# Reordering of the attention set-up: projection groups, PSUM bank assignment, engine split, and where the layernorm statistics and b2 scaling run

A Trainium2 kernel in raw Bass, reviewed for correctness before it was run.

## The reference

~~~python
import numpy as np
import jax
import jax.numpy as jnp
def _softmax(x, axis=-1):
    return jax.nn.softmax(x, axis=axis)
def _gelu(x):
    return jax.nn.gelu(x, approximate=True)
def _silu(x):
    return jax.nn.silu(x)
def _sigmoid(x):
    return jax.nn.sigmoid(x)
def _layernorm(x, axis=-1, eps=1e-05):
    m = jnp.mean(x, axis=axis, keepdims=True)
    v = jnp.var(x, axis=axis, keepdims=True)
    return (x - m) / jnp.sqrt(v + eps)
def _scatter_add(tgt, idx, src, axis=0):
    return tgt.at[idx].add(src)
def _segment_sum(src, seg, n):
    return jax.ops.segment_sum(src, seg, n)
kernel_name = 'mk_flamingo_gated_d1_seqx_r8_78bc29'
def setup_inputs(seed: int=0):
    np.random.seed(seed)
    _w = jnp.asarray
    def _rec_inputs():
        import jax
        import jax.numpy as jnp
        _rk = jax.random.key(seed)
        x = -0.000125 + 0.9999 * jax.random.normal(jax.random.fold_in(_rk, 1), (4, 512, 128), jnp.float32)
        _lenS = 512 - jax.random.randint(jax.random.fold_in(_rk, 7), (4,), 0, max(1, 512 // 4) + 1, jnp.int32)
        _lenS2 = 77 - jax.random.randint(jax.random.fold_in(_rk, 8), (4,), 0, max(1, 77 // 4) + 1, jnp.int32)
        _ctx_768P = jax.random.normal(jax.random.fold_in(_rk, 11), (4, 16, 96), jnp.float32)
        _ctx_768c = jax.random.dirichlet(jax.random.fold_in(_rk, 511), 0.3 * jnp.ones((16,), jnp.float32), (4, 77))
        _ctx_768t = jnp.einsum('bsk,bkd->bsd', _ctx_768c, _ctx_768P)
        _ctx_768t = _ctx_768t * jax.lax.rsqrt(jnp.mean(jnp.square(_ctx_768t)) + 1e-12) * 0.953939
        ctx_768 = 0.00272024 + 0.999456 * (_ctx_768t + 0.3 * jax.random.normal(jax.random.fold_in(_rk, 611), (4, 77, 96), jnp.float32))
        _g = jax.random.normal(jax.random.fold_in(_rk, 9001), (2, 1), jnp.float32)
        _g = jnp.sign(_g) * jnp.maximum(jnp.abs(_g), 1.0) + (_g == 0) * 1.0
        g_xattn = _g[0]
        g_ffn = _g[1]
        return (x, ctx_768, g_xattn, g_ffn)
    x, ctx_768, g_xattn, g_ffn = _rec_inputs()
    def _L0_xattn_setup():
        import jax, jax.numpy as jnp
        import numpy as np
        QUERY_DIM = 128
        CONTEXT_DIM = 96
        HEADS = 8
        DIM_HEAD = 64
        INNER = HEADS * DIM_HEAD
        key = jax.random.key(seed)
        ks = jax.random.split(key, 7)
        B, S, L = (8, 512, 77)
        x = jax.random.normal(ks[0], (B, S, QUERY_DIM), dtype=jnp.float32)
        context = jax.random.normal(ks[1], (B, L, CONTEXT_DIM), dtype=jnp.float32)
        Wq = jax.random.normal(ks[2], (QUERY_DIM, INNER), dtype=jnp.float32) * QUERY_DIM ** (-0.5)
        Wk = jax.random.normal(ks[3], (CONTEXT_DIM, INNER), dtype=jnp.float32) * CONTEXT_DIM ** (-0.5)
        Wv = jax.random.normal(ks[4], (CONTEXT_DIM, INNER), dtype=jnp.float32) * CONTEXT_DIM ** (-0.5)
        Wo = jax.random.normal(ks[5], (INNER, QUERY_DIM), dtype=jnp.float32) * INNER ** (-0.5)
        bo = jax.random.normal(ks[6], (QUERY_DIM,), dtype=jnp.float32) * 0.01
        return {'x': x, 'context': context, 'Wq': Wq, 'Wk': Wk, 'Wv': Wv, 'Wo': Wo, 'bo': bo}
    _L0_xattn_all = _L0_xattn_setup()
    _L0_xattn_in = {k: v for k, v in _L0_xattn_all.items() if k in ('Wq', 'Wk', 'Wv', 'Wo', 'bo')}
    del _L0_xattn_all
    def _L0_ffn_setup():
        import jax, jax.numpy as jnp
        import numpy as np
        B, S, D, E, F = (2, 256, 128, 8, 512)
        key = jax.random.key(seed)
        ks = jax.random.split(key, 4)
        return {'hidden_states': jax.random.normal(ks[0], (B, S, D), dtype=jnp.float32), 'Wr': jax.random.normal(ks[1], (D, E), dtype=jnp.float32) * (1.0 / np.sqrt(D)), 'W1': jax.random.normal(ks[2], (E, D, F), dtype=jnp.float32) * (1.0 / np.sqrt(D)), 'b1': jnp.zeros((E, F), dtype=jnp.float32), 'W2': jax.random.normal(ks[3], (E, F, D), dtype=jnp.float32) * (1.0 / np.sqrt(F)), 'b2': jnp.zeros((E, D), dtype=jnp.float32)}
    _L0_ffn_all = _L0_ffn_setup()
    _L0_ffn_in = {k: v for k, v in _L0_ffn_all.items() if k in ('Wr', 'W1', 'b1', 'W2', 'b2')}
    del _L0_ffn_all
    return {'x': x, 'ctx_768': ctx_768, 'g_xattn': g_xattn, 'g_ffn': g_ffn, 'L0_xattn_Wq': _L0_xattn_in['Wq'], 'L0_xattn_Wk': _L0_xattn_in['Wk'], 'L0_xattn_Wv': _L0_xattn_in['Wv'], 'L0_xattn_Wo': _L0_xattn_in['Wo'], 'L0_xattn_bo': _L0_xattn_in['bo'], 'L0_ffn_Wr': _L0_ffn_in['Wr'], 'L0_ffn_W1': _L0_ffn_in['W1'], 'L0_ffn_b1': _L0_ffn_in['b1'], 'L0_ffn_W2': _L0_ffn_in['W2'], 'L0_ffn_b2': _L0_ffn_in['b2']}
def reference(x, ctx_768, g_xattn, g_ffn, L0_xattn_Wq, L0_xattn_Wk, L0_xattn_Wv, L0_xattn_Wo, L0_xattn_bo, L0_ffn_Wr, L0_ffn_W1, L0_ffn_b1, L0_ffn_W2, L0_ffn_b2):
    import jax
    import jax.numpy as jnp
    def _L0_xattn_ref(x, context, Wq, Wk, Wv, Wo, bo):
        import jax, jax.numpy as jnp
        import numpy as np
        QUERY_DIM = 128
        CONTEXT_DIM = 96
        HEADS = 8
        DIM_HEAD = 64
        INNER = HEADS * DIM_HEAD
        B, S, _ = x.shape
        L = context.shape[1]
        scale = DIM_HEAD ** (-0.5)
        q = (x @ Wq).reshape(B, S, HEADS, DIM_HEAD).transpose(0, 2, 1, 3)
        k = (context @ Wk).reshape(B, L, HEADS, DIM_HEAD).transpose(0, 2, 1, 3)
        v = (context @ Wv).reshape(B, L, HEADS, DIM_HEAD).transpose(0, 2, 1, 3)
        attn = jnp.einsum('bhsd,bhld->bhsl', q, k) * scale
        attn = jax.nn.softmax(attn, axis=-1)
        out = jnp.einsum('bhsl,bhld->bhsd', attn, v)
        out = out.transpose(0, 2, 1, 3).reshape(B, S, INNER)
        return out @ Wo + bo
    def _L0_ffn_ref(hidden_states, Wr, W1, b1, W2, b2):
        import jax, jax.numpy as jnp
        import numpy as np
        B, S, D, E, F = (2, 256, 128, 8, 512)
        b, s, d = hidden_states.shape
        e = Wr.shape[1]
        x = hidden_states.reshape(b * s, d)
        router_logits = x @ Wr
        router_probs = jax.nn.softmax(router_logits, axis=-1)
        expert_idx = jnp.argmax(router_probs, axis=-1)
        p_max = jnp.max(router_probs, axis=-1, keepdims=True)
        def expert_mlp(w1, bb1, w2, bb2):
            h = jax.nn.gelu(x @ w1 + bb1, approximate=False)
            return h @ w2 + bb2
        outs = jax.vmap(expert_mlp)(W1, b1, W2, b2)
        onehot = jax.nn.one_hot(expert_idx, e, dtype=x.dtype)
        next_states = jnp.einsum('te,etd->td', onehot, outs)
        out = p_max * next_states
        return out.reshape(b, s, d)
    x = x + jnp.tanh(g_xattn[0]) * _L0_xattn_ref(_layernorm(x, axis=-1), ctx_768, L0_xattn_Wq, L0_xattn_Wk, L0_xattn_Wv, L0_xattn_Wo, L0_xattn_bo)
    x = x + jnp.tanh(g_ffn[0]) * _L0_ffn_ref(_layernorm(x, axis=-1), L0_ffn_Wr, L0_ffn_W1, L0_ffn_b1, L0_ffn_W2, L0_ffn_b2)
    return x
_drawn_inputs = setup_inputs
def setup_inputs(seed=0):
    import zlib
    import numpy as np
    out = dict(_drawn_inputs(seed))
    spreads = {'L0_ffn_b1': (0.0, 0.354), 'L0_ffn_b2': (0.0, 0.1)}
    factors = {'L0_xattn_bo': 3.489}
    for name, (base, spread) in spreads.items():
        noise = np.random.default_rng([zlib.crc32(name.encode()), seed]).standard_normal(out[name].shape)
        drawn = base * np.exp(spread * noise) if base else spread * noise
        out[name] = jnp.asarray(drawn.astype(out[name].dtype))
    for name, factor in factors.items():
        out[name] = (out[name] * factor).astype(out[name].dtype)
    return out
~~~

## The kernel before

This version passed the check below.

Parts that the change does not touch are left out, as marked.

~~~python
from contextlib import ExitStack
import concourse.bass as bass
from concourse import mybir
F32 = mybir.dt.float32
BF16 = mybir.dt.bfloat16
I32 = mybir.dt.int32
ALU = mybir.AluOpType
ACT = mybir.ActivationFunctionType
AX = mybir.AxisListType.X
P = 128
EPS = 1e-5
def flamingo_block(nc, x, ctx_t, g_xattn, g_ffn, Wq_t, Wk_t, Wv_t, Wo, bo, Wr, W1b1, W2, b2, out):
    B, S, D = x.shape
    C, _, L = ctx_t.shape
    INNER = Wq_t.shape[0]
    DH = 64
    H = INNER // DH
    E, F, _ = W2.shape
    assert W1b1.shape == (E, P, F + F // P)
    T = B * S // P
    NPAIR = T // 2
    PAIRS_PER_BATCH = S // P // 2
    HC = INNER // P
    HPC = P // DH
    FC = F // P
    HL = H * L
    HALF = HL // 2
    NCH = -(-HL // P)
    LASTC = HL - (NCH - 1) * P
    BL = B * L
    SCALE = float(DH) ** -0.5
    NTOK = B * S
    REGION = NTOK
    NJ = T + E - 1
    ROW = D + 4
    MEAN, RSTD, GATE, TOKEN = D, D + 1, D + 2, D + 3
    NW = 6
    DROP = float(2 * NTOK)
    assert D == P and HPC == 2 and HC * D == 512 and LASTC < P
    x_rows = x.rearrange("b s d -> (b s) d")
    out_rows = out.rearrange("b s d -> (b s) d")
    x_tiles = x_rows.rearrange("(t p) d -> p t d", p=P)
    scratch = nc.dram_tensor("expert_rows", [E * REGION, ROW], F32, kind="Internal").ap()
    with ExitStack() as es:
        def sb(name, shape, dt=F32):
            return es.enter_context(nc.sbuf_tensor(name, shape, dt))
        def sem(name):
            return es.enter_context(nc.semaphore(name))
        ctxT = sb("ctxT", [C, BL])
        wqT = sb("wqT", [P, HC, P])
        wkT = sb("wkT", [P, HC, C])
        wvT = sb("wvT", [P, HC, C])
        wo_sb = sb("wo_sb", [P, HC, D])
        qk = sb("qk", [C, H, D])
        vo = sb("vo", [C, H, D])
        A = sb("A", [P, B * HL])
        vwT = sb("vwT", [P, B, HL])
        vw = sb("vw", [P, B, NCH, D])
        wr_sb = sb("wr_sb", [P, E])
        w2_sb = sb("w2_sb", [P, E * FC * D])
# ... lines 61 to 137 left out
        BOUNDED = "the plan keeps every tile inside its expert's region and experts between 0 and E - 1"
        bank = es.enter_context(nc.psum_tensor("bank", [P, 8, 512], F32))
        PT0, PT1, ATT, MISC = 4, 5, 6, 7
        ctx_in, wq_in, wk_in, wv_in, wo_in = (sem(n) for n in ("ctx_in", "wq_in", "wk_in", "wv_in", "wo_in"))
        x_in = [sem(f"x_in{b}") for b in range(B)]
# ... lines 143 to 152 left out
        stats1_ready, mv1_ready, var1_ready, rstd1_ready = sems("stats1_ready", "mv1_ready", "var1_ready", "rstd1_ready")
        xn_ready, xT_ready, xnT_ready = sems("xn_ready", "xT_ready", "xnT_ready")
        scores_ready, max_ready, exp_ready = sem2("scores_ready"), sem2("max_ready"), sem2("exp_ready")
        rsum_ready, probs_ready = sem2("rsum_ready"), sem2("probs_ready")
        pT_ready, probsT_ready = sem2("pT_ready"), sem2("probsT_ready")
        attn_ready, resid_ready, stats2_ready = sem2("attn_ready"), sem2("resid_ready"), sem2("stats2_ready")
        mv2_ready, var2_ready, rstd2_ready, stats_in_rows, xn2_ready, x2T_ready, xn2T_ready = sems(
            "mv2_ready", "var2_ready", "rstd2_ready", "stats_in_rows", "xn2_ready", "x2T_ready", "xn2T_ready")
        logits_ready, neg_lmax_ready, below_ready, marks_ready, first_ready, onehot_ready = sems(
            "logits_ready", "neg_lmax_ready", "below_ready", "marks_ready", "first_ready", "onehot_ready")
        running_ready, lexp_ready = sem2("running_ready"), sem("lexp_ready")
        lsum_ready, gate_ready = sems("lsum_ready", "gate_ready")
        rank_ready, rank_read = sems("rank_ready", "rank_read")
        payload_ready = sem2("payload_ready")
        scattered = sem2("scattered")
        cnt_ready, plan_step = sem("cnt_ready"), sem("plan_step")
        erows_in, w1_in = semk("erows_in"), semk("w1_in")
        exn_ready, exT_psum, exT_ready = semk("exn_ready"), semk("exT_psum"), semk("exT_ready")
        h_ready, hbias_ready, hid_ready = semk("h_ready"), semk("hbias_ready"), semk("hid_ready")
        y_ready, ybias_ready, eout_ready, stored = semk("y_ready"), semk("ybias_ready"), semk("eout_ready"), semk("stored")
        HPH = H // 2
        start_groups = [("qk", 0, 0, "dve"), ("qk", 1, 1, "act"), ("A", (0, 0), 2, "dve"), ("A", (0, 1), 3, "act"),
                        ("vo", 0, PT0, "dve"), ("vo", 1, PT1, "dve"), ("vwT", (0, 0), ATT, "dve"), ("vwT", (0, 1), MISC, "dve"),
                        ("A", (1, 0), PT0, "dve"), ("A", (1, 1), PT1, "dve"), ("vw", 0, ATT, "dve"), ("vw_last", (0, 1), MISC, "dve")]
        late_groups = [("A", (b, half), (ATT, MISC)[half], ("dve", "act")[half]) for b in range(2, B) for half in range(2)]
        late_groups += [("vwT", (b, half), (PT0, PT1, ATT, MISC)[(2 * b + half) % 4], ("dve", "act")[half])
                        for b in range(1, B) for half in range(2)]
        late_groups += [("vw", b, (PT0, PT1, ATT, MISC)[b], ("dve", "act")[b % 2]) for b in range(1, B)]
        late_groups += [("vw_last", (1, B), PT0, "dve")]
        groups = start_groups + late_groups
        QK, X0, X1, LATE = 0, 4, 6, len(start_groups)
        LATE_PT = LATE + 2 * (B - 2)
        def emptied(eng, n):
            who = groups[n][3]
            count = sum(1 for g in groups[:n + 1] if g[3] == who)
            eng.wait_ge(setup_act if who == "act" else setup_dve, count)
        def group(what, index):
            return next(n for n, g in enumerate(groups) if g[:2] == (what, index))
        def last_in_bank(b, before):
            return max((n for n, g in enumerate(groups[:before]) if g[2] == b), default=None)
        def empty(eng, src_bank, what, i):
            act = eng is nc.scalar
            def copy(dst, src, scale=None):
                if act:
                    return nc.scalar.activation(dst, src, ACT.Copy, scale=1.0 if scale is None else scale)
                if scale is None:
                    return nc.vector.tensor_copy(dst, src)
                return nc.vector.tensor_scalar(dst, src, scale, None, ALU.mult)
            if what == "qk":
                return copy(qk[:, i * HC:(i + 1) * HC, :].rearrange("c h d -> c (h d)"), bank[0:C, src_bank, :], SCALE)
            if what == "vo":
                return copy(vo[:, i * HC:(i + 1) * HC, :].rearrange("c h d -> c (h d)"), bank[0:C, src_bank, :], tg[0:C, 0:1])
            if what == "A":
                b, half = i
                return copy(A[:, b * HL + half * HALF:b * HL + (half + 1) * HALF], bank[:, src_bank, 0:HALF])
            if what == "vwT":
                b, half = i
                return copy(vwT[:, b, half * HALF:(half + 1) * HALF], bank[:, src_bank, 0:HALF])
            if what == "vw":
                return copy(vw[:, i, 0:NCH - 1, :].rearrange("p c d -> p (c d)"), bank[:, src_bank, :])
            lo, hi = i
            return copy(vw[0:LASTC, lo:hi, NCH - 1, :],
                        bank[0:LASTC, src_bank, 0:(hi - lo) * D].rearrange("p (b d) -> p b d", b=hi - lo))
        def fixed_wait(eng):
            eng.wait_ge(consts, 1)
        def one(t, lo=0, hi=D):
            return lambda tensor: tensor[:, bass.ds(t, 1), lo:hi].rearrange("p o d -> p (o d)")
        LOOP = (4, NPAIR - 2)
# ... lines 221 to 227 left out
        def runs(j, lag=0, ahead=0):
            return not isinstance(j, int) or (j >= lag and j + ahead < NPAIR)
        def normalise_x(dve, p, first=False):
            if not first:
                dve.wait_ge(xT_ready, p)
            for i in range(2):
# ... lines 234 to 236 left out
        def copy_xT(dve, p):
            dve.wait_ge(xT_ready, p + 1)
            nc.vector.tensor_copy(xnT[:, :, :].rearrange("p i k -> p (i k)"), bank[:, MISC, 0:2 * P]).then_inc(xnT_ready, 1)
        def head_max(dve, p, s):
            dve.wait_ge(scores_ready[s], p + 1)
# ... lines 242 to 247 left out
        def residual(dve, p, s):
            dve.wait_ge(attn_ready[s], p + 1)
            nc.vector.tensor_tensor(one(2 * p + s)(rows), bank[:, ATT, 0:D], one(2 * p + s)(x_sb), ALU.add)\
                .then_inc(resid_ready[s], 1)
        def residual_stats(dve, p, s):
# ... lines 253 to 268 left out
        def copy_x2T(dve, r):
            dve.wait_ge(x2T_ready, r + 1)
            nc.vector.tensor_copy(xn2T[:, :, :].rearrange("p i k -> p (i k)"), bank[:, MISC, 0:2 * P]).then_inc(xn2T_ready, 1)
        def by_expert(v):
            return v.unsqueeze(1).to_broadcast([P, 2, E])
# ... lines 274 to 296 left out
        def count_tokens(dve, r, i):
            dve.wait_ge(running_ready[0], r + 1) if i else dve.wait_ge(onehot_ready, r + 1)
            nc.vector.tensor_tensor(one(2 * r + i + 1, 0, E)(running), one(2 * r + i, 0, E)(running),
                                    onehot[:, i, :], ALU.add).then_inc(running_ready[i], 1)
        def own_rank(dve, r, b=MISC):
            dve.wait_ge(rank_ready, r + 1)
            nc.vector.tensor_tensor(place[:, :, :], bank[:, b, 0:2 * E].rearrange("p (i e) -> p i e", i=2),
# ... lines 304 to 336 left out
        TB = S // P
        X_RANGES = ((0, TB), (TB, 2 * TB), (2 * TB, T))
        block = es.enter_context(nc.Block())
        @block.sync
        def _(sp):
# ... lines 342 to 353 left out
            sp.wait_ge(bo4_ready, 1)
            sp.dma_start(vw[LASTC:LASTC + 1, :, NCH - 1, :], bo4[:, :, :]).then_inc(bias_row_in, 16)
            sp.dma_start(w2_sb[:, :].rearrange("p (e c d) -> p e c d", e=E, c=FC),
                         W2.rearrange("e (c p) d -> p e c d", p=P)).then_inc(w2_in, 16)
# ... lines 358 to 390 left out
        def _(pool):
# ... lines 392 to 433 left out
            def scatter(i, placed):
                fixed_wait(pool)
                pool.wait_ge(payload_ready[i], placed)
                nc.gpsimd.indirect_dma_start(scratch, bass.IndirectOffsetOnAxis(place_i[:, i:i + 1], 0),
                                             payload[:, i, :], None,
                                             bounds_check=E * REGION - 1, oob_is_err=False)\
                    .then_inc(scattered[i], 16)
            def pair(j, placed):
                normalise(j, 0)
                if runs(j, lag=3):
                    scatter(0, placed)
                normalise(j, 1)
                if runs(j, lag=1):
                    invert_std(j - 1)
                if runs(j, lag=3):
                    scatter(1, placed)
                if isinstance(j, int) and j < 1:
                    invert_std_x(2)
                    pool.wait_ge(b2_in, 16)
                    pool.wait_ge(tanh_ready, 1)
                    nc.gpsimd.tensor_tensor(b2_bc[:, :], b2_bc[:, :], tg[:, 1:2].to_broadcast([P, E * D]), ALU.mult)\
                        .then_inc(b2_scaled, 1)
            invert_std_x(0)
            invert_std_x(1)
            pool.wait_ge(pads_out, 16 * E)
            for j in range(LOOP[0]):
                pair(j, j - 2)
            with pool.Fori(LOOP[0] - 2, LOOP[1] - 2) as placed:
                pair(placed + 2, placed)
            pair(NPAIR - 2, NPAIR - 4)
            pair(NPAIR - 1, NPAIR - 3)
            scatter(0, NPAIR - 2)
            scatter(1, NPAIR - 2)
            invert_std(NPAIR - 1)
            for placed in (NPAIR - 1, NPAIR):
                for i in range(2):
                    scatter(i, placed)
# ... lines 471 to 481 left out
            for k in range(NW):
                pool.wait_ge(stored[k], 16 * len(range(k, NJ, NW)))
        @block.scalar
        def _(act):
            act.dma_start(wqT[:, :, :], Wq_t.rearrange("(c p) d -> p c d", p=P)).then_inc(wq_in, 16)
            act.dma_start(gates[:, 0:1], g_xattn.rearrange("(o g) -> o g", o=1).partition_broadcast(P)).then_inc(gates_in, 16)
            act.dma_start(gates[:, 1:2], g_ffn.rearrange("(o g) -> o g", o=1).partition_broadcast(P)).then_inc(gates_in, 16)
            act.dma_start(bo_row[:, :], bo.rearrange("(o d) -> o d", o=1)).then_inc(bo_in, 16)
            act.dma_start(wr_sb[:, :], Wr).then_inc(wr_in, 16)
            act.wait_ge(gates_in, 32)
            nc.scalar.activation(tg[:, :], gates[:, :], ACT.Tanh).then_inc(tanh_ready, 1)
            def exps(p, s):
                act.wait_ge(max_ready[s], p + 1)
                if not (isinstance(p, int) and p < 1):
                    act.wait_ge(pT_ready[s], p)
                for h in range(H):
                    src = bank[:, 2 * s + h // (H // 2), (h % (H // 2)) * L:(h % (H // 2) + 1) * L]
# ... lines 499 to 501 left out
            def copy_probsT(p, s):
                act.wait_ge(pT_ready[s], p + 1)
                nc.scalar.activation(probsT[:, s, 0:NCH - 1, :].rearrange("p c k -> p (c k)"),
                                     bank[:, PT0, :], ACT.Copy)
                nc.scalar.activation(probsT[0:LASTC + 1, s, NCH - 1, :], bank[0:LASTC + 1, PT1, 0:P], ACT.Copy)\
                    .then_inc(probsT_ready[s], 1)
            def router_exps(r):
                act.wait_ge(below_ready, r + 1)
                if not (isinstance(r, int) and r < 1):
                    act.wait_ge(lsum_ready, r)
                nc.scalar.activation(lexp[:, :, :].rearrange("p i e -> p (i e)"),
                                     below_max[:, :, :].rearrange("p i e -> p (i e)"), ACT.Exp).then_inc(lexp_ready, 1)
            def pair(j):
# ... lines 515 to 520 left out
                copy_probsT(j, 1)
                if isinstance(j, int) and j < 1:
                    empty_groups(LATE, len(groups))
            def empty_groups(lo, hi):
                for n in range(lo, hi):
                    what, i, b, who = groups[n]
                    if who == "act":
                        act.wait_ge(setup_ready, n + 1)
                        empty(nc.scalar, b, what, i).then_inc(setup_act, 1)
            empty_groups(0, LATE)
            exps(0, 0)
            pairs(act, pair)
            router_exps(NPAIR - 2)
            router_exps(NPAIR - 1)
            nc.scalar.activation(gelu_warm[:, :], ident[:, 0:1], ACT.Gelu)
            def copy_rowsT(k, uses):
                act.wait_ge(exT_psum[k], uses)
                if k < 2 and isinstance(uses, int) and uses < 2:
                    pass
                else:
                    act.wait_ge(h_ready[(k - 2) % NW], uses - (k < 2))
                nc.scalar.activation(exT[:, k % 2, :], bank[:, k % 2, 0:P], ACT.Copy).then_inc(exT_ready[k], 1)
            def gelu(k, uses):
                act.wait_ge(hbias_ready[k], uses)
                if not (k < 2 and isinstance(uses, int) and uses < 2):
                    act.wait_ge(y_ready[(k - 2) % NW], uses - (k < 2))
                nc.scalar.activation(hid[:, k % 2, :, :].rearrange("p c k -> p (c k)"),
                                     hbias[:, k % 2, :, :].rearrange("p c k -> p (c k)"), ACT.Gelu)\
# ... lines 549 to 559 left out
        def _(pe):
            def setup(lo, hi):
                for n in range(lo, hi):
                    what, i, b, _ = groups[n]
                    if (prev := last_in_bank(b, n)) is not None:
                        emptied(pe, prev)
                    if what in ("qk", "vo"):
                        pe.wait_ge(wk_in if what == "qk" else wv_in, 16)
                        pe.wait_ge(wq_in if what == "qk" else wo_in, 16)
                        w, m = (wkT, wqT) if what == "qk" else (wvT, wo_sb)
                        at = i * DH
# ... lines 571 to 573 left out
                    elif what in ("A", "vwT"):
                        w = qk if what == "A" else vo
                        batch, half = i
                        for side in range(HPC):
                            emptied(pe, group("qk" if what == "A" else "vo", side))
                        pe.wait_ge(ctx_in, 16)
                        for n_head in range(HPH):
                            h = half * HPH + n_head
                            step = nc.tensor.matmul(bank[:, b, n_head * L:(n_head + 1) * L], w[:, h % HPC * HC + h // HPC, :],
                                                    ctxT[:, batch * L:(batch + 1) * L], start=True, stop=True)
                    elif what == "vw":
                        for half in range(2):
                            emptied(pe, group("vwT", (i, half)))
                        for c in range(NCH - 1):
                            step = nc.tensor.transpose(bank[:, b, c * P:(c + 1) * P], vwT[:, i, c * P:(c + 1) * P], ident[:, :])
                    else:
                        lo, hi = i
                        for k in range(lo, hi):
                            step = nc.tensor.transpose(bank[0:LASTC, b, (k - lo) * P:(k - lo + 1) * P], vwT[:, k, (NCH - 1) * P:HL],
                                                       ident[:, :])
                    step.then_inc(setup_ready, 1)
            def transpose_x(p, guard=None):
# ... lines 596 to 598 left out
                for i in range(2):
                    step = nc.tensor.transpose(bank[:, MISC, i * P:(i + 1) * P], xn[:, i, :], ident[:, :])
                step.then_inc(xT_ready, 1)
            def scores(p, s):
                pe.wait_ge(xnT_ready, p + 1)
                if not (isinstance(p, int) and p < 1):
                    pe.wait_ge(exp_ready[s], p)
                if isinstance(p, int) and s == 0 and p % PAIRS_PER_BATCH == 0:
                    for half in range(2):
                        emptied(pe, group("A", (p // PAIRS_PER_BATCH, half)))
                for half in range(2):
                    step = nc.tensor.matmul(bank[:, 2 * s + half, 0:HALF], xnT[:, s, :],
                                            A[:, bass.ds(p // PAIRS_PER_BATCH * HL + half * HALF, HALF)],
                                            start=True, stop=True)
                step.then_inc(scores_ready[s], 1)
            def transpose_probs(p, s):
                pe.wait_ge(probs_ready[s], p + 1)
                if isinstance(p, int) and p < 2 and s == 0:
                    emptied(pe, last_in_bank(PT0, (LATE, len(groups))[p]))
                    emptied(pe, last_in_bank(PT1, (LATE, len(groups))[p]))
                if not (isinstance(p, int) and p < 1 and s == 0):
                    pe.wait_ge(probsT_ready[1 - s], p + s)
                for c in range(NCH - 1):
                    nc.tensor.transpose(bank[:, PT0, c * P:(c + 1) * P], probs[:, s, c * P:(c + 1) * P], ident[:, :])
                nc.tensor.transpose(bank[0:LASTC + 1, PT1, 0:P], probs[:, s, (NCH - 1) * P:HL + 1], ident[:, :])\
                    .then_inc(pT_ready[s], 1)
            def attend(p, s):
                pe.wait_ge(probsT_ready[s], p + 1)
                if isinstance(p, int) and p < 1 and s == 0:
                    pe.wait_ge(bias_row_in, 16)
                    emptied(pe, last_in_bank(ATT, len(groups)))
                    emptied(pe, group("vw_last", (0, 1)))
                else:
                    pe.wait_ge(resid_ready[1 - s], p + s)
                if isinstance(p, int) and p == PAIRS_PER_BATCH and s == 0:
                    for n in range(LATE, len(groups)):
                        emptied(pe, n)
                for c in range(NCH):
                    k = P if c < NCH - 1 else LASTC + 1
                    step = nc.tensor.matmul(bank[:, ATT, 0:D], probsT[0:k, s, c, :],
                                            vw[0:k, bass.ds(p // PAIRS_PER_BATCH, 1), c, :].rearrange("p o d -> p (o d)"),
                                            start=c == 0, stop=c == NCH - 1)
                step.then_inc(attn_ready[s], 1)
            def transpose_x2(r, guard):
                pe.wait_ge(xn2_ready, r + 1)
                pe.wait_ge(*guard)
                for i in range(2):
                    step = nc.tensor.transpose(bank[:, MISC, i * P:(i + 1) * P], xn2[:, i, :], ident[:, :])
                step.then_inc(x2T_ready, 1)
            def router(r):
                pe.wait_ge(xn2T_ready, r + 1)
                pe.wait_ge(wr_in, 16)
                for i in range(2):
                    step = nc.tensor.matmul(bank[:, MISC, i * E:(i + 1) * E], xn2T[:, i, :], wr_sb[:, :], start=True, stop=True)
                step.then_inc(logits_ready, 1)
            def ranks(r, b=MISC):
                pe.wait_ge(onehot_ready, r + 1)
                pe.wait_ge(running_ready[0], r + 1)
                nc.tensor.matmul(bank[:, b, 0:2 * E], tri[:, :], onehot[:, :, :].rearrange("p i e -> p (i e)"),
                                 start=True, stop=False)
                nc.tensor.matmul(bank[:, b, 0:2 * E], ones_bf[:, :], region_at[:, :].unsqueeze(1).to_broadcast([P, 2, E]),
                                 start=False, stop=False)
                nc.tensor.matmul(bank[:, b, 0:2 * E], ones_bf[:, :],
                                 running[:, bass.ds(2 * r, 2), :].rearrange("p i e -> p (i e)"),
                                 start=False, stop=True).then_inc(rank_ready, 1)
            def pair(j):
                if runs(j, ahead=1):
                    scores(j + 1, 0)
                if runs(j, lag=2):
                    transpose_x2(j - 2, (rank_read, j - 2) if runs(j, lag=3) else (xnT_ready, j + 2))
                transpose_probs(j, 0)
                if runs(j, lag=1):
                    attend(j - 1, 1)
                if runs(j, lag=2):
                    router(j - 2)
                if runs(j, ahead=1):
                    scores(j + 1, 1)
                if runs(j, ahead=2):
                    if isinstance(j, int) and j < 1:
                        emptied(pe, last_in_bank(MISC, LATE))
                    transpose_x(j + 2, (below_ready, j - 1) if runs(j, lag=2) else (xnT_ready, j + 2))
                transpose_probs(j, 1)
                if isinstance(j, int) and j < 1:
                    pe.wait_ge(xnT_ready, 3)
                    setup(LATE, LATE_PT)
                    pe.wait_ge(probsT_ready[1], 1)
                    setup(LATE_PT, len(groups))
                attend(j, 0)
                if runs(j, lag=2):
                    if runs(j, ahead=2):
                        pe.wait_ge(xnT_ready, j + 3)
                    ranks(j - 2)
            def warm_up(n):
                for _ in range(n):
                    nc.tensor.matmul(bank[:, 0, :], ones_bf[:, :], ones_bf[:, :].unsqueeze(1).to_broadcast([P, 4, P]),
                                     start=True, stop=True)
            pe.wait_ge(memsets, 1)
            warm_up(14)
            pe.wait_ge(consts, CONSTS)
            setup(QK, X0)
            transpose_x(0)
            setup(X0, X0 + 1)
            for n in range(X0):
                emptied(pe, n)
            scores(0, 0)
            scores(0, 1)
            setup(X0 + 1, X1)
            transpose_x(1, (xnT_ready, 1))
            pe.wait_ge(xnT_ready, 2)
            setup(X1, LATE)
            pairs(pe, pair)
            r = NPAIR - 1
            transpose_x2(r - 1, (rank_read, r - 1))
            attend(r, 1)
            router(r - 1)
            transpose_x2(r, (below_ready, r))
            ranks(r - 1, PT0)
            router(r)
            ranks(r)
            pe.wait_ge(running_ready[1], NPAIR)
            nc.tensor.matmul(bank[:, PT1, 0:E], ones_bf[:, :], running[:, T, :], start=True, stop=True).then_inc(cnt_ready, 1)
            warm_up(25)
            def transpose_rows(k, uses):
                pe.wait_ge(exn_ready[k], uses)
                if not (k < 2 and isinstance(uses, int) and uses < 2):
                    pe.wait_ge(exT_ready[(k - 2) % NW], uses - (k < 2))
                nc.tensor.transpose(bank[:, k % 2, 0:P], exn[:, k % 2, :], ident[:, :]).then_inc(exT_psum[k], 1)
            def hidden(k, uses):
                pe.wait_ge(exT_ready[k], uses)
                pe.wait_ge(w1_in[k], 16 * uses)
                if not (k < 2 and isinstance(uses, int) and uses < 2):
                    pe.wait_ge(hbias_ready[(k - 2) % NW], uses - (k < 2))
                for c in range(FC):
# ... lines 732 to 734 left out
            def outputs(k, uses, w2_at):
                pe.wait_ge(hid_ready[k], uses)
                if not (k < 2 and isinstance(uses, int) and uses < 2):
                    pe.wait_ge(ybias_ready[(k - 2) % NW], uses - (k < 2))
                for c in range(FC):
# ... lines 740 to 755 left out
        def _(dve):
            def statistics(t):
                nc.vector.bn_stats(stats1[:, t, :], x_sb[:, t, :]).then_inc(stats1_ready, 1)
            def aggregate(n):
                lo, hi = X_RANGES[n]
                for t in range(lo, hi):
                    dve.wait_ge(stats1_ready, t + 1)
                    nc.vector.bn_aggr(mv1[:, t, :], stats1[:, t, :]).then_inc(mv1_ready, 1)
                dve.wait_ge(mv1_ready, hi)
                nc.vector.tensor_scalar(rstd1[:, lo:hi].unsqueeze(2), mv1[:, lo:hi, 1:2], EPS, None, ALU.add)\
                    .then_inc(var1_ready, 1)
            def empty_group(g):
                dve.wait_ge(setup_ready, g + 1)
                empty(nc.vector, groups[g][2], *groups[g][:2]).then_inc(setup_dve, 1)
            def batch_statistics(b):
                dve.wait_ge(x_in[b], 16)
                for t in range(b * TB, (b + 1) * TB):
                    statistics(t)
            batch_statistics(0)
            aggregate(0)
            empty_group(group("qk", 0))
            dve.wait_ge(rstd1_ready, 1)
            normalise_x(dve, 0, True)
            empty_group(group("A", (0, 0)))
            copy_xT(dve, 0)
            normalise_x(dve, 1)
            batch_statistics(1)
            head_max(dve, 0, 0)
            empty_group(group("vo", 0))
            head_max(dve, 0, 1)
            aggregate(1)
            empty_group(group("vo", 1))
            copy_xT(dve, 1)
            dve.wait_ge(bo_in, 16)
            dve.wait_ge(tanh_ready, 1)
            nc.vector.tensor_scalar(bo4[:, :, :], bo_row[:, :].unsqueeze(1).to_broadcast([1, B, D]), tg[0:1, 0:1],
                                    None, ALU.mult).then_inc(bo4_ready, 1)
            for g in range(X1, LATE):
                empty_group(g)
                if g == X1 + 2:
                    invert_sums(dve, 0, 0)
            dve.wait_ge(consts, CONSTS)
            def pair(j):
                if isinstance(j, int) and j < 1:
                    invert_sums(dve, j, 1)
                if runs(j, lag=1):
                    residual(dve, j - 1, 0)
                if runs(j, lag=3):
                    own_rank(dve, j - 3)
                if runs(j, lag=1):
                    residual_stats(dve, j - 1, 0)
                if runs(j, lag=3):
                    sum_exps(dve, j - 3)
                if runs(j, ahead=1):
                    head_max(dve, j + 1, 0)
                if runs(j, lag=3):
                    gate(dve, j - 3)
                    send_payload(dve, j - 3, 0)
                if not (isinstance(j, int) and j < 1):
                    invert_sums(dve, j, 1)
                if runs(j, lag=2):
                    copy_x2T(dve, j - 2)
                if runs(j, ahead=2):
                    if isinstance(j, int) and j + 2 in (PAIRS_PER_BATCH, 2 * PAIRS_PER_BATCH):
                        dve.wait_ge(rstd1_ready, (j + 2) // PAIRS_PER_BATCH + 1)
                    normalise_x(dve, j + 2)
                if runs(j, lag=3):
                    send_payload(dve, j - 3, 1)
                if runs(j, lag=1):
                    residual(dve, j - 1, 1)
                if runs(j, lag=2):
                    max_logit(dve, j - 2)
                if runs(j, lag=1):
                    residual_stats(dve, j - 1, 1)
                if runs(j, lag=2):
                    subtract_max(dve, j - 2)
                if runs(j, lag=1):
                    aggregate_x2(dve, j - 1)
                if runs(j, lag=2):
                    mark_maxima(dve, j - 2)
                if runs(j, ahead=1):
                    head_max(dve, j + 1, 1)
                if runs(j, lag=2):
                    first_maximum(dve, j - 2)
                if runs(j, ahead=2):
                    copy_xT(dve, j + 2)
                if isinstance(j, int) and j < 1:
                    for g in range(LATE, len(groups)):
                        if groups[g][3] == "dve":
                            empty_group(g)
                        if g - LATE in (0, 2):
                            batch_statistics(2 + (g - LATE) // 2)
                    aggregate(2)
                if runs(j, ahead=1):
                    invert_sums(dve, j + 1, 0)
                if runs(j, lag=2):
                    mark_expert(dve, j - 2)
                    count_tokens(dve, j - 2, 0)
                    count_tokens(dve, j - 2, 1)
                if runs(j, lag=1):
                    normalise_x2(dve, j - 1)
            pairs(dve, pair)
            r = NPAIR - 1
            residual(dve, r, 0)
            own_rank(dve, r - 2)
            residual_stats(dve, r, 0)
            sum_exps(dve, r - 2)
            copy_x2T(dve, r - 1)
            gate(dve, r - 2)
            for i in range(2):
                send_payload(dve, r - 2, i)
# ... lines 867 to 877 left out
            copy_x2T(dve, r)
            own_rank(dve, r - 1, PT0)
            sum_exps(dve, r - 1)
            gate(dve, r - 1)
# ... lines 882 to 900 left out
            dve.wait_ge(cnt_ready, 1)
            plan(nc.vector.tensor_tensor(above[:, :, :], bank[:, PT1, 0:E].unsqueeze(2).to_broadcast([P, E, T]),
                                         tile_edge[:, :].unsqueeze(1).to_broadcast([P, E, T]), ALU.is_gt))
            plan(nc.vector.tensor_copy(cnt[:, :], bank[:, PT1, 0:E]))
            send_payload(dve, r, 1)
            need()
# ... lines 907 to 923 left out
            plan(nc.vector.tensor_scalar(where_i[:, 1, :], expert, float(P), None, ALU.mult))
            assert steps[0] == EXPERTS_PLANNED
            plan(nc.vector.tensor_scalar(last_start[:, :], count_change, first_free[:, :], 0.0, ALU.add, ALU.max))
            plan(nc.vector.tensor_tensor(wanted[:, :], tile_row[:, :], first_row, ALU.subtract))
# ... lines 928 to 930 left out
            plan(nc.vector.scalar_tensor_tensor(where_i[:, 0, :], expert, float(REGION), start[:, :], ALU.mult, ALU.add))
            assert steps[0] == ROWS_PLANNED
            plan(nc.vector.tensor_scalar(w2_at_i[:, :], expert, float(FC * D), None, ALU.mult))
            plan(nc.vector.tensor_scalar(b2_at_i[:, :], expert, float(D), None, ALU.mult))
# ... lines 935 to 985 left out
EXPERTS_PLANNED = 12
ROWS_PLANNED = 16
PLAN_STEPS = 23
CONSTS = 14
_INS = ['x', 'ctx_t', 'g_xattn', 'g_ffn', 'Wq_t', 'Wk_t', 'Wv_t', 'L0_xattn_Wo', 'L0_xattn_bo',
        'L0_ffn_Wr', 'W1b1', 'L0_ffn_W2', 'L0_ffn_b2']
_OUTS = [((4, 512, 128), 'float32')]
def kernel(**inputs):
# ... lines 994 to 1006 left out
    for name in _INS:
        a = _np.ascontiguousarray(laid[name])
        arrays[f"in_{name}_dram"] = a
        args.append(nc.dram_tensor(f"in_{name}_dram", a.shape, _mybir.dt.from_np(a.dtype), kind="ExternalInput").ap())
    for i, (shape, dtype) in enumerate(_OUTS):
        dt = _mybir.dt.from_np(_np.dtype(dtype))
        args.append(nc.dram_tensor(f"out_{i}_dram", shape, dt, kind="ExternalOutput").ap())
# ... lines 1014 to 1018 left out
~~~

## The change

The change shortens the start-up phase before the paired loop. The value/output product groups move ahead of the score matrices, with one half emptied by the scalar engine, and banks are reassigned so that the MISC bank stays free for the transposes of x. The score matrices of batches 2 and 3 are built inside pair 0, between the score and probability work, and are all emptied by the vector engine. Statistics for the later batches move earlier on the vector engine, and the b2 scaling on the pool engine moves from pair 0 to pair 1.

~~~diff
--- before.py
+++ after.py
@@ -35,9 +35,9 @@
     ROW = D + 4
     MEAN, RSTD, GATE, TOKEN = D, D + 1, D + 2, D + 3
     NW = 6
     DROP = float(2 * NTOK)
-    assert D == P and HPC == 2 and HC * D == 512 and LASTC < P
+    assert B == 4 and D == P and HPC == 2 and HC * D == 512 and LASTC < P
     x_rows = x.rearrange("b s d -> (b s) d")
     out_rows = out.rearrange("b s d -> (b s) d")
     x_tiles = x_rows.rearrange("(t p) d -> p t d", p=P)
     scratch = nc.dram_tensor("expert_rows", [E * REGION, ROW], F32, kind="Internal").ap()
@@ -170,18 +170,18 @@
         exn_ready, exT_psum, exT_ready = semk("exn_ready"), semk("exT_psum"), semk("exT_ready")
         h_ready, hbias_ready, hid_ready = semk("h_ready"), semk("hbias_ready"), semk("hid_ready")
         y_ready, ybias_ready, eout_ready, stored = semk("y_ready"), semk("ybias_ready"), semk("eout_ready"), semk("stored")
         HPH = H // 2
-        start_groups = [("qk", 0, 0, "dve"), ("qk", 1, 1, "act"), ("A", (0, 0), 2, "dve"), ("A", (0, 1), 3, "act"),
-                        ("vo", 0, PT0, "dve"), ("vo", 1, PT1, "dve"), ("vwT", (0, 0), ATT, "dve"), ("vwT", (0, 1), MISC, "dve"),
-                        ("A", (1, 0), PT0, "dve"), ("A", (1, 1), PT1, "dve"), ("vw", 0, ATT, "dve"), ("vw_last", (0, 1), MISC, "dve")]
-        late_groups = [("A", (b, half), (ATT, MISC)[half], ("dve", "act")[half]) for b in range(2, B) for half in range(2)]
+        start_groups = [("qk", 0, 0, "dve"), ("qk", 1, 1, "act"), ("vo", 0, PT0, "dve"), ("vo", 1, PT1, "act"),
+                        ("A", (0, 0), 2, "dve"), ("A", (0, 1), 3, "act"), ("vwT", (0, 0), PT0, "dve"), ("vwT", (0, 1), PT1, "dve"),
+                        ("A", (1, 0), ATT, "dve"), ("A", (1, 1), PT0, "dve"), ("vw", 0, PT1, "dve"), ("vw_last", (0, 1), ATT, "dve")]
+        late_groups = [("A", (b, half), (ATT, MISC)[half], "dve") for b in range(2, B) for half in range(2)]
         late_groups += [("vwT", (b, half), (PT0, PT1, ATT, MISC)[(2 * b + half) % 4], ("dve", "act")[half])
                         for b in range(1, B) for half in range(2)]
         late_groups += [("vw", b, (PT0, PT1, ATT, MISC)[b], ("dve", "act")[b % 2]) for b in range(1, B)]
         late_groups += [("vw_last", (1, B), PT0, "dve")]
         groups = start_groups + late_groups
-        QK, X0, X1, LATE = 0, 4, 6, len(start_groups)
+        X0, X1, LATE = 6, 8, len(start_groups)
         LATE_PT = LATE + 2 * (B - 2)
         def emptied(eng, n):
             who = groups[n][3]
             count = sum(1 for g in groups[:n + 1] if g[3] == who)
@@ -448,8 +448,9 @@
                 if runs(j, lag=3):
                     scatter(1, placed)
                 if isinstance(j, int) and j < 1:
                     invert_std_x(2)
+                if isinstance(j, int) and j == 1:
                     pool.wait_ge(b2_in, 16)
                     pool.wait_ge(tanh_ready, 1)
                     nc.gpsimd.tensor_tensor(b2_bc[:, :], b2_bc[:, :], tg[:, 1:2].to_broadcast([P, E * D]), ALU.mult)\
                         .then_inc(b2_scaled, 1)
@@ -661,27 +662,31 @@
                 nc.tensor.matmul(bank[:, b, 0:2 * E], ones_bf[:, :],
                                  running[:, bass.ds(2 * r, 2), :].rearrange("p i e -> p (i e)"),
                                  start=False, stop=True).then_inc(rank_ready, 1)
             def pair(j):
+                first = isinstance(j, int) and j < 1
                 if runs(j, ahead=1):
                     scores(j + 1, 0)
+                if first:
+                    setup(LATE, LATE + 2)
                 if runs(j, lag=2):
                     transpose_x2(j - 2, (rank_read, j - 2) if runs(j, lag=3) else (xnT_ready, j + 2))
                 transpose_probs(j, 0)
+                if first:
+                    setup(LATE + 2, LATE_PT)
                 if runs(j, lag=1):
                     attend(j - 1, 1)
                 if runs(j, lag=2):
                     router(j - 2)
                 if runs(j, ahead=1):
                     scores(j + 1, 1)
                 if runs(j, ahead=2):
-                    if isinstance(j, int) and j < 1:
-                        emptied(pe, last_in_bank(MISC, LATE))
+                    if first:
+                        emptied(pe, last_in_bank(MISC, LATE_PT))
                     transpose_x(j + 2, (below_ready, j - 1) if runs(j, lag=2) else (xnT_ready, j + 2))
                 transpose_probs(j, 1)
-                if isinstance(j, int) and j < 1:
+                if first:
                     pe.wait_ge(xnT_ready, 3)
-                    setup(LATE, LATE_PT)
                     pe.wait_ge(probsT_ready[1], 1)
                     setup(LATE_PT, len(groups))
                 attend(j, 0)
                 if runs(j, lag=2):
@@ -694,18 +699,16 @@
                                      start=True, stop=True)
             pe.wait_ge(memsets, 1)
             warm_up(14)
             pe.wait_ge(consts, CONSTS)
-            setup(QK, X0)
+            setup(0, X0)
             transpose_x(0)
-            setup(X0, X0 + 1)
+            setup(X0, X1)
             for n in range(X0):
                 emptied(pe, n)
             scores(0, 0)
             scores(0, 1)
-            setup(X0 + 1, X1)
             transpose_x(1, (xnT_ready, 1))
-            pe.wait_ge(xnT_ready, 2)
             setup(X1, LATE)
             pairs(pe, pair)
             r = NPAIR - 1
             transpose_x2(r - 1, (rank_read, r - 1))
@@ -775,29 +778,35 @@
             aggregate(0)
             empty_group(group("qk", 0))
             dve.wait_ge(rstd1_ready, 1)
             normalise_x(dve, 0, True)
+            empty_group(group("vo", 0))
+            batch_statistics(1)
             empty_group(group("A", (0, 0)))
             copy_xT(dve, 0)
             normalise_x(dve, 1)
-            batch_statistics(1)
+            for half in range(2):
+                empty_group(group("vwT", (0, half)))
             head_max(dve, 0, 0)
-            empty_group(group("vo", 0))
+            aggregate(1)
             head_max(dve, 0, 1)
-            aggregate(1)
-            empty_group(group("vo", 1))
             copy_xT(dve, 1)
+            batch_statistics(2)
             dve.wait_ge(bo_in, 16)
             dve.wait_ge(tanh_ready, 1)
             nc.vector.tensor_scalar(bo4[:, :, :], bo_row[:, :].unsqueeze(1).to_broadcast([1, B, D]), tg[0:1, 0:1],
                                     None, ALU.mult).then_inc(bo4_ready, 1)
             for g in range(X1, LATE):
                 empty_group(g)
-                if g == X1 + 2:
+                if g == X1 + 1:
+                    batch_statistics(3)
                     invert_sums(dve, 0, 0)
+            aggregate(2)
             dve.wait_ge(consts, CONSTS)
             def pair(j):
                 if isinstance(j, int) and j < 1:
+                    empty_group(LATE)
+                    empty_group(LATE + 1)
                     invert_sums(dve, j, 1)
                 if runs(j, lag=1):
                     residual(dve, j - 1, 0)
                 if runs(j, lag=3):
@@ -807,8 +816,11 @@
                 if runs(j, lag=3):
                     sum_exps(dve, j - 3)
                 if runs(j, ahead=1):
                     head_max(dve, j + 1, 0)
+                if isinstance(j, int) and j < 1:
+                    for g in range(LATE + 2, LATE_PT):
+                        empty_group(g)
                 if runs(j, lag=3):
                     gate(dve, j - 3)
                     send_payload(dve, j - 3, 0)
                 if not (isinstance(j, int) and j < 1):
@@ -839,14 +851,11 @@
                     first_maximum(dve, j - 2)
                 if runs(j, ahead=2):
                     copy_xT(dve, j + 2)
                 if isinstance(j, int) and j < 1:
-                    for g in range(LATE, len(groups)):
+                    for g in range(LATE_PT, len(groups)):
                         if groups[g][3] == "dve":
                             empty_group(g)
-                        if g - LATE in (0, 2):
-                            batch_statistics(2 + (g - LATE) // 2)
-                    aggregate(2)
                 if runs(j, ahead=1):
                     invert_sums(dve, j + 1, 0)
                 if runs(j, lag=2):
                     mark_expert(dve, j - 2)
~~~

## The check

The check is the build for the chip, then a run in the instruction-level simulator with its race detector on. The run must end, and the outputs must be finite and agree with the reference within bounds. The ways it can end:

A. it passes
B. a data race: two accesses to the same memory (SBUF, PSUM or DRAM) that nothing orders, a PSUM bank conflict among them
C. a semaphore race: a wait that different increments can meet, or an increment or clear that is not ordered with a wait and can change what the wait sees
D. deadlock or hang: instructions wait on each other for ever, whether the build finds the cycle, the simulator stops, or the run times out
E. NaN or inf turns up in an output or on the way
F. wrong values: finite, but they differ from the reference by more than the check allows
G. a read of memory that was never written or still holds another tile's data, or an access out of bounds
H. the build refuses the kernel: no space, an operand or instruction that the hardware rules do not allow, or a check of the builder such as low-precision accumulation
I. the chip stops the program with an error

## The review, before the run

Sizes: B=4, T=16, NPAIR=8, HL=616, NCH=5, LASTC=104. The new list has 26 groups, with X0=6, X1=8, LATE=12 and LATE_PT=16.

**Counts for `emptied`.** The vector engine empties 0, 2, 4, 6, 7, then 8–11, 12–13, 14–15, and then 16, 18, 20, 23, 25. The scalar engine empties 1, 3, 5 and then 17, 19, 21, 22, 24. Both follow list order, so the counts in `emptied` name the right groups.

**Banks.**
- PT0 is used by groups 2, 6 and 9, then by the probability transposes, then by 18 and 25. PT1 is used by 3, 7 and 10, then the transposes, then 19 and 22. Each step waits through `last_in_bank`. `transpose_probs(0, 0)` waits for 9 and 10, and `probsT_ready[1]` guards 18 and 19. Safe.
- MISC has no start group any more, so group 13 finds `prev` None. The bank held `transpose_x(1)`. `scores(1, 0)`, issued just before, waits `xnT_ready` ≥ 2, which is `copy_xT(1)`. Safe.
- `transpose_x(2)` waits for `last_in_bank(MISC, LATE_PT)`, which is group 15. `xnT_ready` ≥ 3 guards group 17. Safe.
- Banks 0–3 are emptied by `for n in range(X0)` before `scores(0, ·)`. Safe.
- ATT runs 8, 11, 12, 14, 16, 20, 23, and `attend(0, 0)` waits for 23 and 11. Safe.

**Cycles.**
- In pair 0 the PE needs 12 and 13 emptied before it builds 14 and 15. The vector engine empties those first, then runs `invert_sums(0, 1)` and `head_max(1, 0)`, whose inputs are already issued. No cycle found.
- `batch_statistics(2)` now precedes `bo4_ready`. The hidden sync lines must therefore load x before `sp.wait_ge(bo4_ready, 1)`, which is likely since W2 follows that wait.

**Statistics.** `aggregate(1)` and `aggregate(2)` follow their batches. `normalise_x` still waits `rstd1_ready` 2 and 3. Safe.

**b2 scaling.** It moves to static pair 1 with its `tanh_ready` wait intact. Safe.

**`tg`, the least trusted place.** The scalar engine writes it with `nc.scalar.activation(tg[:, :], gates[:, :], ACT.Tanh).then_inc(tanh_ready, 1)`. Both `vo` evacuations read it: `empty` passes `tg[0:C, 0:1]` as the scale. Neither `empty` nor `empty_group` waits on `tanh_ready`; the latter has only `dve.wait_ge(setup_ready, g + 1)`.

Before the change, `vo` 0 came after `head_max(dve, 0, 0)`. That waits on `scores_ready`, which the PE raises only after `emptied` for groups 1 and 3, both scalar-engine copies issued after the Tanh. The order was real but indirect.

Now `empty_group(group("vo", 0))` follows `normalise_x(dve, 0, True)` directly. By then the vector engine has waited on these:
- `x_in[0]`, `stats1_ready` and `mv1_ready`;
- `rstd1_ready` ≥ 1, from the pool, whose own visible tanh wait comes later;
- `setup_ready` ≥ 1 and ≥ 3.

The third `setup_ready` increment is PE group 2. Groups 0–2 are the first in their banks, so no `emptied` runs, and the PE has waited only for `memsets`, `consts` and the weight DMAs. None of these follows the Tanh, since the scalar block increments none of them after it. The explicit `dve.wait_ge(tanh_ready, 1)` stands much later, before `bo4`. So a scalar-engine write and a vector-engine read of `tg` are unordered.

**`tg` on the scalar engine.** `vo` 1 is now a scalar-engine copy with `scale=tg[0:C, 0:1]`. It waits only for `setup_ready` ≥ 4 and reads what an earlier instruction of the same engine wrote, with no wait on `tanh_ready`. The Trainium skill's page "VectorE: DVE Perf Modes" records that a same-engine read-after-write is not safe without a semaphore, and includes a ScalarE result used as a scale. Elsewhere the kernel waits on its own semaphores for this (`stats1_ready`, `running_ready`).

In time the Tanh probably finishes first: the PE runs 14 warm-up matmuls, and x must arrive and be normalised. Values would then be right, and the detector would be what objects.

**Operand form.** Copy with a per-partition scale is an ordinary ACTIVATE operand, so a build refusal is unlikely.

Chances: A 9%, B 82%, C 1%, D 3%, E 1%, F 1%, G 1%, H 2%, I 0%.

Forecast: B.

## The result

The version failed with a data race.

~~~text
RaceCondition: Single-core race (core 0)
READ(tg) without proper synchronization with prior op WRITE(tg) which is Activation instruction #6, but this READ is only synchronized with Activation instructions through #0.
Prior Instruction I-626 : ACT Activation wait:S[gates_in]>=32 out=[dt.float32@tg_set:[[2, 128], [1, 2]]] in=[dt.float32@gates_set:[[2, 128], [1, 2]], 0, 1, 0] func=ActivationFunctionType.Tanh  update:S[tanh_ready]++1
Current Instruction I-2406 : DVE TensorScalarPtr wait:S[setup_ready]>=3 out=[dt.float32@vo_set:[[1024, 96], [1, 512]]] in=[dt.float32@bank_set+2048:[[4096, 96], [1, 512]], dt.float32@tg_set:[[2, 96], [1, 1]]] op0=AluOpType.mult reverse0=False op1=AluOpType.bypass reverse1=False apply_transpose=False is_tensor_scalar_addr=False is_scalar_tensor_tensor=False is_tensor_tensor_scan=False negate_second_output=False  update:S[setup_dve]++1
~~~

## The repair

A later version passed the same check. Against the failing version:

~~~diff
--- before.py
+++ after.py
@@ -522,18 +522,19 @@
                 copy_probsT(j, 1)
                 if isinstance(j, int) and j < 1:
                     empty_groups(LATE, len(groups))
             def empty_groups(lo, hi):
                 for n in range(lo, hi):
                     what, i, b, who = groups[n]
                     if who == "act":
                         act.wait_ge(setup_ready, n + 1)
                         empty(nc.scalar, b, what, i).then_inc(setup_act, 1)
+            act.wait_ge(tanh_ready, 1)
             empty_groups(0, LATE)
             exps(0, 0)
             pairs(act, pair)
             router_exps(NPAIR - 2)
             router_exps(NPAIR - 1)
             nc.scalar.activation(gelu_warm[:, :], ident[:, 0:1], ACT.Gelu)
             def copy_rowsT(k, uses):
                 act.wait_ge(exT_psum[k], uses)
                 if k < 2 and isinstance(uses, int) and uses < 2:
@@ -773,18 +774,19 @@
             def batch_statistics(b):
                 dve.wait_ge(x_in[b], 16)
                 for t in range(b * TB, (b + 1) * TB):
                     statistics(t)
             batch_statistics(0)
             aggregate(0)
             empty_group(group("qk", 0))
             dve.wait_ge(rstd1_ready, 1)
             normalise_x(dve, 0, True)
+            dve.wait_ge(tanh_ready, 1)
             empty_group(group("vo", 0))
             batch_statistics(1)
             empty_group(group("A", (0, 0)))
             copy_xT(dve, 0)
             normalise_x(dve, 1)
             for half in range(2):
                 empty_group(group("vwT", (0, half)))
             head_max(dve, 0, 0)
             aggregate(1)
~~~

## Which parts matter

Each of these was run through the same check:

- only the part of the repair at lines 531 to 531 (from `empty_groups(0, LATE)`) of the failing version: failed with a data race, as before
- only the part of the repair at lines 782 to 782 (from `empty_group(group("vo", 0))`) of the failing version: failed with a data race, as before

## Why

**The fault.** `tg` holds the two tanh gates. The scalar engine writes it once, with `nc.scalar.activation(tg[:, :], gates[:, :], ACT.Tanh).then_inc(tanh_ready, 1)`. In the printed code the b2 scaling on the pool engine and the `bo4` product on the vector engine wait for it with an explicit `wait_ge(tanh_ready, 1)`. The evacuation of a `vo` group also reads it, because `empty` passes `tg[0:C, 0:1]` as the scale. Neither `empty`, `empty_group` nor `empty_groups` waits on `tanh_ready`.

**Why the earlier order passed.** Both `vo` groups were emptied by the vector engine, the first after `head_max(dve, 0, 0)`. That waits on `scores_ready`. The PE raises `scores_ready` only after `for n in range(X0): emptied(pe, n)`, with X0 = 4. Groups 1 and 3 were scalar-engine copies issued after the Tanh, so waiting for them also covered the Tanh. The ordering was real but a by-product.

**What the change did.** It removed that by-product in two places.

- `empty_group(group("vo", 0))` now follows `normalise_x(dve, 0, True)`. Group 2 waits only for `setup_ready` ≥ 3. PE groups 0 to 2 are the first groups in banks 0, 1 and 4, so no `emptied` runs there and no scalar copy lies on the path.
- `("vo", 1, PT1, "act")` makes the scalar engine read `tg`, which it wrote itself, after waiting only for `setup_ready` ≥ 4.

**The message.** The current instruction waits `S[setup_ready]>=3`, writes `vo_set`, and reads `bank_set+2048` and `tg_set`. The offset 2048 is 4 × 512, which is bank PT0, so this is the evacuation of `vo` 0. The prior instruction is the Tanh, Activation #6. The read is ordered with that engine only through #0. Five `dma_start` calls precede the Tanh in the scalar block, so counting from one makes the Tanh #6 and #0 nothing at all. That numbering is a reading, but either way the Tanh is not covered.

**The repair.** Both added lines wait on the producer's own completion semaphore.

- `dve.wait_ge(tanh_ready, 1)` before `empty_group(group("vo", 0))` orders the read named in the message.
- `act.wait_ge(tanh_ready, 1)` before `empty_groups(0, LATE)` orders the scalar engine's read in the evacuation of `vo` 1.

These are cures, not silencers: each makes the reader wait until the write has finished. Neither can hang, because the Tanh stands before the scalar wait in that engine's order, waits only for the two gate loads and needs nothing from the vector engine.

**What the part runs decide.** Each line alone still failed with a data race, so both are needed.

- The scalar wait alone does not help the vector engine, because the group 2 path passes through no scalar instruction after the Tanh.
- The vector wait alone leaves one candidate visible in the code, the same-engine read in `vo` 1. The message of that run is not shown, so this identification is an inference.

**What plays no part.** The new bank assignment, the moved statistics, the moved b2 scaling and the pair 0 group set-up stay as they are in the repaired version, which passed. The later `dve.wait_ge(tanh_ready, 1)` before `bo4` stays too, and is now redundant on that engine.

**Not settled.** No value was shown to be wrong, and the evidence does not show how far ahead of its readers the Tanh finishes.

## On a chip

The vector engine's read could do harm: the Trainium skill's overview page says engines synchronise only through semaphores, so a late gate load would scale `vo` by whatever `tg` held, although the warm-up and normalising work probably let the Tanh finish first. The scalar engine's own read is probably less exposed, because the group 1 copy stands between the Tanh and `vo` 1. The skill page "VectorE: DVE Perf Modes" reports stale same-engine reads between consecutive instructions, a ScalarE accumulator output used as the next op's scale among them, and says that one intervening DVE op removes them; it names no such remedy for the scalar engine, and no chip run of this kernel is shown.

## The review in hindsight

The review was right, and the deciding step was to list what the vector engine had waited on before `empty_group(group("vo", 0))` and to ask whether any of it follows the Tanh. It also traced why the old order was safe: "The order was real but indirect." It then found the second unordered read, in `vo` 1 on the scalar engine. The part runs are consistent with that, since neither wait alone passes.

The support for that second read is loose in one respect. The review says that the page "includes a ScalarE result used as a scale". The page's case is an accumulator output used by the very next op, and it adds that one intervening op removes the stale read on the vector engine. Here the scalar engine empties group 1 between the Tanh and group 3, which the group list shows. The checker still demands the wait, but the page's measurements do not cover this case, so they do not show harm on a chip here.

## What to carry to other kernels

When work is moved earlier or to another engine, list every operand it reads, scale and bias operands included, and find the wait that covers each one's writer. An operand with no wait of its own may have been ordered only through some other wait that used to come first. Check a read that moves onto the engine which wrote the operand in the same way, since program order may not cover it: here each wait alone still failed, and both together passed.
